# A change to a kernel

A Trainium2 kernel in raw Bass. Each change is traced through the code before it is run; then its result is given, and at the end why.

## The inputs

The reference program's inputs, by name, type and shape:

~~~text
x: float32 [8, 256, 128]
ctx_1024: float32 [8, 512, 128]
mask_BxSxS2_bf0: bool [8, 256, 512]
g_xattn: float32 [1]
g_ffn: float32 [1]
L0_xattn_W_Q: float32 [128, 128]
L0_xattn_W_K: float32 [128, 128]
L0_xattn_W_V: float32 [128, 128]
L0_xattn_W_O: float32 [128, 128]
L0_ffn_Wg: float32 [128, 8]
L0_ffn_W1: float32 [8, 128, 256]
L0_ffn_b1: float32 [8, 256]
L0_ffn_W2: float32 [8, 256, 128]
L0_ffn_b2: float32 [8, 128]
~~~

## The kernel

This version passes the check below. Parts that the changes do not touch are left out, as marked.

~~~python
from contextlib import ExitStack
import concourse.bass as bass
from concourse import mybir
F32 = mybir.dt.float32
BF16 = mybir.dt.bfloat16
U8 = mybir.dt.uint8
U32 = mybir.dt.uint32
I32 = mybir.dt.int32
ALU = mybir.AluOpType
ACT = mybir.ActivationFunctionType
AX_X = mybir.AxisListType.X
P = 128
B = 8
S = 256
S2 = 512
D = 128
H = 16
DK = D // H
QT = S // P
KC = S2 // P
PAIRS = H // 2
E = 8
HC = 2
VW = 32
UNITS = 2 * PAIRS
GROUPS = 4
# ... lines 27 to 46 stand in the diff
        self.n = 2 * r + off
        self.turn = r + off // 2
        self.par = off % 2
        self.first = isinstance(self.n, int) and self.n == 0
# ... lines 51 to 53 left out
def count(batch, per, k):
    return per * batch.n + k
def hold(engine, semaphore, value):
    engine.wait_ge(semaphore, value)
    engine.nop(nofuse=True)
# ... lines 59 to 70 left out
def build(nc, x, ctxT, mask, gates, wqT, wkT, wvT, woT, wg, w1, b1, w2, b2, eye, out):
    with ExitStack() as stack:
        def sb(name, shape, dt):
            return stack.enter_context(nc.sbuf_tensor(name, shape, dt))
# ... lines 75 to 80 left out
        maskb = [sb(f"maskb{p}", [P, QT, S2], BF16) for p in range(2)]
        k_stack = [sb(f"k_stack{p}", [P, PAIRS, S2], BF16) for p in range(2)]
        q_stack = [sb(f"q_stack{p}", [P, PAIRS, S], BF16) for p in range(2)]
        v_sb = [sb(f"v_sb{p}", [P, KC, H, VW], F32) for p in range(2)]
        k_parts = sb("k_parts", [P, 3, S2], BF16)
        q_parts = sb("q_parts", [P, 3, S], BF16)
        k_rest = sb("k_rest", [P, S2], F32)
        q_rest = sb("q_rest", [P, S], F32)
        probs = sb("probs", [P, 2, 4, 2, 2 * S], F32)
        eye_f = sb("eye_f", [P, P], F32)
        eye_b = sb("eye_b", [P, P], BF16)
# ... lines 92 to 96 left out
        w1_sb = sb("w1_sb", [P, E, HC * P], F32)
        w2_sb = sb("w2_sb", [P, E, HC, D], F32)
# ... lines 99 to 101 left out
        gate_t = sb("gate_t", [P, 2], F32)
# ... lines 103 to 111 left out
        xn2T = [sb(f"xn2T{p}", [P, S], F32) for p in range(2)]
        row_max = sb("row_max", [P, QT, 2, PAIRS], F32)
# ... lines 114 to 116 left out
        att_sb = sb("att_sb", [P, 2, S], F32)
        den = sb("den", [P, 16], F32)
        rden = sb("rden", [P, 16], F32)
# ... lines 120 to 126 stand in the diff
        expert_sum = sb("expert_sum", [P, QT], F32)
        expert_inv = sb("expert_inv", [P, QT], F32)
        expert_p = sb("expert_p", [P, QT, E], F32)
        top_p = sb("top_p", [P, QT, 8], F32)
        top_i = sb("top_i", [P, QT, 8], U32)
        top_f = sb("top_f", [P, QT, 2], F32)
# ... lines 133 to 139 stand in the diff
        any_flag = sb("any_flag", [1, 1], I32)
        bank = [stack.enter_context(nc.psum_tensor(f"bank{i}", [P, 512], F32)) for i in range(4, 8)]
# ... lines 142 to 149 stand in the diff
        w_in = sem("w_in")
        mask_in = sem("mask_in")
# ... lines 152 to 155 left out
        q_scratch_out = sem("q_scratch_out")
        k_scratch_out = sem("k_scratch_out")
        stack_in = [[sem(f"stack_in{p}_{half}") for half in range(2)] for p in range(2)]
        neg_max_in = [[sem(f"neg_max_in{p}_{half}") for half in range(2)] for p in range(2)]
        out_done = sem("out_done")
        stack_ones = sem("stack_ones")
        v_filled = sem("v_filled")
        numbers_set = sem("numbers_set")
        eye_b_set = sem("eye_b_set")
        half_set = sem("half_set")
# ... lines 166 to 174 left out
        xnT_ready = sem("xnT_ready")
        q_mm = sem("q_mm")
        k_mm = sem("k_mm")
        v_mm = sem("v_mm")
        q1_ready = sem("q1_ready")
        q_rest_ready = sem("q_rest_ready")
        q_low_ready = sem("q_low_ready")
        k1_ready = sem("k1_ready")
        k_rest_ready = sem("k_rest_ready")
        k_low_ready = sem("k_low_ready")
        v_ready = sem("v_ready")
        maskb_ready = sem("maskb_ready")
        mx_mm = sem("mx_mm")
        mx_read = sem("mx_read")
        neg_max_step = sem("neg_max_step")
        neg_max_mm = sem("neg_max_mm")
        neg_maxT_ready = sem("neg_maxT_ready")
        st_mm = sem("st_mm")
        probs_ready = sem("probs_ready")
        av_mm = sem("av_mm")
        att_ready = sem("att_ready")
        attT_mm = sem("attT_mm")
        den_step = sem("den_step")
        att_n_ready = sem("att_n_ready")
        att_nT_mm = sem("att_nT_mm")
        att_nT_ready = sem("att_nT_ready")
        proj_mm = sem("proj_mm")
        x2_ready = sem("x2_ready")
# ... lines 203 to 205 left out
        xn2T_mm = sem("xn2T_mm")
        xn2T_ready = sem("xn2T_ready")
        logits_mm = sem("logits_mm")
        logits_step = sem("logits_step")
        logits_read = sem("logits_read")
# ... lines 211 to 213 left out
        routeT_mm = sem("routeT_mm")
        routeT_ready = sem("routeT_ready")
        b2_mm = sem("b2_mm")
        acc_set = sem("acc_set")
        h_mm = sem("h_mm")
        h_ready = sem("h_ready")
        y_mm = sem("y_mm")
        acc_step = sem("acc_step")
        out_ready = sem("out_ready")
        block = stack.enter_context(nc.Block())
        @block.sync
        def _(sp):
# ... lines 226 to 232 left out
            def load_mask(n):
                if not n.early:
                    hold(sp, maskb_ready, count(n, 1, -1))
                sp.dma_start(mask_sb[n.par][:, :, :], mask_tiles[:, n.tiles(), :]).then_inc(batch_mask_in[n.par], 16)
            sp.dma_start(x_all[:, 0:QT, :], x_tiles[:, 0:QT, :]).then_inc(x_in, 16)
            for dst, src in ((eye_f, eye), (wq_sb, wqT), (wk_sb, wkT), (wv_sb, wvT)):
                sp.dma_start(dst[:, :], src).then_inc(w_in, 16)
# ... lines 240 to 268 stand in the diff
                    hold(sp, neg_max_in[a.par][half], 16 * MAX_DMAS * a.turn)
                sp.dma_start(max_scratch[a.par, half], neg_maxT[:, :]).then_inc(max_scratch_out, 16)
                hold(sp, max_scratch_out, count(a, 32, 16 * (half + 1)))
                rows = max_scratch[a.par, half].rearrange("(m j i) n -> j m i n", j=2, i=HALF)
                for j in range(2):
                    r0 = 64 * j + QK_ROWS
# ... lines 275 to 297 left out
            for dst, src in ((wo_sb[:, :], woT), (wg_sb[:, :], wg), (w1_sb[:, :, :], w1), (b1_sb[:, :, :], b1),
                             (w2_sb[:, :, :, :], w2), (b2_sb[:, :], b2)):
                sp.dma_start(dst, src).then_inc(ffn_in, 16)
            later_steps(sp, step)
            sp.wait_ge(out_done, 16 * B)
# ... lines 303 to 323 stand in the diff
            def rstd(n, step_sem, dst, ready):
                hold(gp, step_sem, count(n, 5, 5))
                gp.tensor_tensor(dst[:, :], var_eps[:, :], minus_half[:, :], ALU.pow).then_inc(ready, 1)
            def mask_bias(a):
                if not a.early:
                    gp.wait_ge(st_mm, count(a, 2 * UNITS, -2 * UNITS))
                hold(gp, batch_mask_in[a.par], 16 * (a.turn + 1))
                gp.tensor_scalar(maskb[a.par][:, :, :], mask_sb[a.par][:, :, :], MASKED, 1.0, ALU.mult, ALU.mult
                                 ).then_inc(maskb_ready, 1)
# ... lines 333 to 338 stand in the diff
                    low_parts(p, q_parts, q_rest, q_rest_ready, q_low_ready, q_scratch_out)
                if c:
# ... lines 341 to 383 stand in the diff
                if v == 0:
# ... lines 385 to 405 stand in the diff
                for t in range(QT):
                    mm = pe.transpose(out_t[0:M_ROWS * 2 * HALF, t * P:(t + 1) * P],
                                      neg_max_parts[:, t, :, :].rearrange("p m h -> p (m h)"), eye_b[:, :])
                mm.then_inc(neg_max_mm, 1)
            def scores(b, u, masked):
# ... lines 411 to 417 stand in the diff
                        r0, ch = 64 * j, 2 * half + cc
                        rows = QK_ROWS + M_ROWS
                        mm = pe.matmul(st_bank[:, j, cc * S:(cc + 1) * S],
                                       k_stack[b.par][r0:r0 + rows, i, ch * P:(ch + 1) * P],
                                       q_stack[b.par][r0:r0 + rows, i, :], start=True, stop=True, skip_group_check=masked)
                        if masked:
                            for t in range(QT):
                                mm = pe.matmul(st_bank[:, j, cc * S + t * P:cc * S + (t + 1) * P],
                                               maskb[b.par][:, t, ch * P:(ch + 1) * P], eye_b[:, :],
# ... lines 427 to 457 stand in the diff
                        mm = pe.transpose(misc[:, k * P:(k + 1) * P], att_sb[:, gl, t * P:(t + 1) * P], eye_f[:, :])
                mm.then_inc(attT_mm, 1)
# ... lines 460 to 483 stand in the diff
            def gate(c):
                pe.wait_ge(xn2T_ready, count(c, 1, 1))
                for t in range(QT):
# ... lines 487 to 498 stand in the diff
                for t in range(QT):
# ... lines 500 to 570 stand in the diff
            pe.wait_ge(k_rest_ready, 1)
            pe.transpose(misc[0:1, 0:P], any_col[:, :], eye_f[:, :]).then_inc(any_mm, 1)
# ... lines 573 to 579 left out
        def _(act):
            act.wait_ge(ffn_in, 16)
            act.activation(gate_t[:, :], gates_sb[:, :], ACT.Tanh).then_inc(gates_set, 1)
            def copy_xnT(a):
                act.wait_ge(xnT_mm, count(a, 1, 1))
                act.copy(xnT[:, :], misc[:, 0:S]).then_inc(xnT_ready, 1)
# ... lines 586 to 592 stand in the diff
                if a.first:
                    act.wait_ge(v_filled, 4)
                if not a.early:
                    act.wait_ge(av_mm, count(a, 4, -4))
                act.copy(v_sb[a.par][:, :, :, 0:DK].rearrange("p c h d -> p (c h) d"),
                         misc[:, :].rearrange("p (c d) -> p c d", d=DK)).then_inc(v_ready, 1)
# ... lines 599 to 606 left out
            def copy_heads(b, hh):
                act.wait_ge(av_mm, count(b, 4, 2 * hh + 2))
                if not (b.first and hh == 0):
                    act.wait_ge(attT_mm, count(b, 2, hh))
                act.copy(att_sb[:, :, :].rearrange("p g s -> p (g s)"), av_bank[:, :]).then_inc(att_ready, 1)
# ... lines 612 to 614 left out
            def copy_x2T(c):
                act.wait_ge(xn2T_mm, count(c, 1, 1))
                act.copy(xn2T[c.par][:, :], misc[:, 0:S]).then_inc(xn2T_ready, 1)
            def route_exp(c):
                act.wait_ge(logits_read, count(c, 1, 1))
                act.activation(expert_e[:, :, :], logit_d[:, :, :], ACT.Exp).then_inc(expert_e_ready, 1)
            def copy_routeT(c):
                act.wait_ge(routeT_mm, count(c, 1, 1))
# ... lines 623 to 667 stand in the diff
        @block.vector
        def _(dve):
# ... lines 670 to 686 left out
            def rest(a, high, parts, dst, width, low, ready):
                dve.wait_ge(high, count(a, 1, 1))
# ... lines 689 to 698 stand in the diff
                dve.tensor_scalar(neg_max[:, :, :, :], row_max[:, :, :, pairs], LOWEST, -1.0, ALU.max, ALU.mult
                                  ).then_inc(neg_max_step, 1)
                dve.wait_ge(neg_max_step, count(a, 6, 3 * half + 1))
                if not (a.first and half == 0):
                    dve.wait_ge(neg_max_mm, count(a, 2, half))
                src = neg_max[:, :, :, :].rearrange("p t j i -> p t (j i)")
                dve.tensor_copy(neg_max_parts[:, :, 0, :], src).then_inc(neg_max_step, 1)
                dve.wait_ge(neg_max_step, count(a, 6, 3 * half + 2))
                dve.tensor_tensor(neg_max_parts[:, :, 1, :], src, neg_max_parts[:, :, 0, :], ALU.subtract
                                  ).then_inc(neg_max_step, 1)
            def copy_maxT(n, half):
                dve.wait_ge(neg_max_mm, count(n, 2, half + 1))
                if not (n.first and half == 0):
                    dve.wait_ge(max_scratch_out, count(n, 32, 16 * half))
                dve.tensor_copy(neg_maxT[:, :], misc[:, :].bitcast(BF16)[0:M_ROWS * 2 * HALF, 0:S]
                                ).then_inc(neg_maxT_ready, 1)
            def normalise(b, hh):
                dve.wait_ge(attT_mm, count(b, 2, hh + 1))
                heads = misc[:, :].rearrange("p (k w) -> p k w", w=VW)
                dve.tensor_scalar(den[:, :], heads[:, :, DK], 1e-30, None, ALU.max).then_inc(den_step, 1)
                dve.wait_ge(den_step, count(b, 4, 2 * hh + 1))
                dve.reciprocal(rden[:, :], den[:, :]).then_inc(den_step, 1)
                dve.wait_ge(den_step, count(b, 4, 2 * hh + 2))
                if hh == 0 and not b.first:
                    dve.wait_ge(att_nT_mm, count(b, 1, 0))
                half = H // 2
                dve.tensor_tensor(
                    att_n[:, :, hh * 64:(hh + 1) * 64].rearrange("p t (h d) -> p t h d", d=DK),
                    misc[:, :].rearrange("p (t h w) -> p t h w", t=QT, h=half)[:, :, :, 0:DK],
                    rden[:, :].rearrange("p (t h) -> p t h", t=QT).unsqueeze(3).to_broadcast([P, QT, half, DK]),
                    ALU.mult).then_inc(att_n_ready, 1)
# ... lines 730 to 745 left out
            def route(c):
# ... lines 747 to 763 left out
                link(dve.tensor_copy(top_f[:, :, :], top_i[:, :, 0:2]))
                for m in range(2):
# ... lines 766 to 778 stand in the diff
                        dve.wait_ge(acc_set, count(c, 1, 1))
                        dve.wait_ge(route_ready, count(c, 1, 1))
                    else:
# ... lines 782 to 830 stand in the diff
            first_step(step)
            dve.wait_ge(mask_in, 16)
            dve.tensor_reduce(any_col[:, :], mask_all[:, :, :].rearrange("p t k -> p (t k)").bitcast(I32), AX_X, ALU.max
# ... lines 834 to 839 left out
            dve.wait_ge(numbers_set, 1)
            later_steps(dve, step)
def kernel(x, ctx_1024, mask_BxSxS2_bf0, g_xattn, g_ffn, L0_xattn_W_Q, L0_xattn_W_K, L0_xattn_W_V, L0_xattn_W_O,
           L0_ffn_Wg, L0_ffn_W1, L0_ffn_b1, L0_ffn_W2, L0_ffn_b2):
    import numpy as np
# ... lines 845 to 851 stand in the diff
        "mask": np.asarray(mask_BxSxS2_bf0),
        "gates": np.ascontiguousarray(np.broadcast_to(
            np.concatenate([np.asarray(g_xattn), np.asarray(g_ffn)])[None, :], (P, 2))),
# ... lines 855 to 872 left out
~~~

## The check

Each version is built for the chip and then run in the instruction-level simulator with its race detector on. The run must end, and the outputs must be finite and agree with the reference within bounds. A version can fail by a data race, a semaphore race, a deadlock, NaN or inf, wrong values, a read of memory that it has not written, or a refusal by the build. The simulator fills memory that was never written with NaN and refuses most reads of bytes that still belong to an earlier tile.

## Change 1, to the kernel above

~~~diff
--- before.py
+++ after.py
@@ -27,20 +27,23 @@
 SCALE = 1.0 / float(DK) ** 0.5
 EPS = 1e-5
 MASKED = -1e30
+TWO_ONES = 1.0 + 0x3F80 * 2.0 ** -23
 LOWEST = -1e29
-K_PARTS = [0, 0, 0, 1, 1, 2]
-Q_PARTS = [0, 1, 2, 0, 1, 0]
-TERMS = len(K_PARTS)
+Q_RUNS = [(0, 3, 1), (0, 2, 1), (0, 1, 1)]
+K_RUNS = [(0, 1, 3), (1, 1, 2), (2, 1, 1)]
+TERMS = 6
 QK_ROWS = TERMS * DK
 M_ROWS = 2
-STACK_DMAS = 2 * (TERMS + TERMS)
+SCRATCH_DMAS = 2 * len(Q_RUNS)
+STACK_DMAS = 2 * 2
 MAX_DMAS = 2
 HALF = PAIRS // 2
 MX_UNITS = [(i, qt) for i in range(PAIRS) for qt in range(QT)]
-HIDDEN_SLOTS = {9: 0, 11: 1, 13: 2, 15: 3, 1: 4, 3: 5, 5: 6, 7: 7}
-OUT_SLOTS = {13: 0, 1: 1, 5: 2, 8: 3}
-ADD_SLOTS = {14: 0, 2: 1, 6: 2, 9: 3}
-OUT_NEXT = 10
+HIDDEN_SLOTS = {11 + 2 * x: x for x in range(3)}
+LATER_HIDDEN_SLOTS = {2 * x - 5: x for x in range(3, E)}
+OUT_SLOTS = {14: 0}
+LATER_OUT_SLOTS = {2 * x - 2: x for x in range(1, E)}
+ADD_SLOTS = {4 * p + 1: p for p in range(E // 2)}
 ROUTE_STEPS = 9
 class Batch:
     def __init__(self, r, off):
@@ -120,7 +123,7 @@
         att_n = sb("att_n", [P, QT, D], F32)
         att_nT = sb("att_nT", [P, S], F32)
         h_sb = sb("h_sb", [P, 4, HC, S], F32)
-        acc = sb("acc", [P, QT, D], F32)
+        acc = [sb(f"acc{p}", [P, QT, D], F32) for p in range(2)]
         logit_top = sb("logit_top", [P, QT, 8], F32)
         logit_d = sb("logit_d", [P, QT, E], F32)
         expert_e = sb("expert_e", [P, QT, E], F32)
@@ -133,7 +136,7 @@
         is_top = sb("is_top", [P, 2, QT, E], F32)
         chosen = sb("chosen", [P, QT, E], F32)
         expert_no = sb("expert_no", [P, QT, E], F32)
-        route_w = sb("route_w", [P, QT, E], F32)
+        route_w = [sb(f"route_w{p}", [P, QT, E], F32) for p in range(2)]
         route_wT = sb("route_wT", [E, S], F32)
         any_col = sb("any_col", [P, 1], F32)
         any_row = sb("any_row", [1, 1], F32)
@@ -142,8 +145,8 @@
         st_bank = stack.enter_context(nc.psum_tensor("st_bank", [P, 2, 512], F32))
         mx_bank = stack.enter_context(nc.psum_tensor("mx_bank", [P, 2, 512], F32))
         av_bank, h_bank, y_bank, misc = bank
-        k_scratch = nc.dram_tensor("k_scratch", [2, 3, P, S2], BF16, kind="Internal").ap()
-        q_scratch = nc.dram_tensor("q_scratch", [2, 3, P, S], BF16, kind="Internal").ap()
+        k_scratch = nc.dram_tensor("k_scratch", [2, 2, TERMS * DK, PAIRS, S2], BF16, kind="Internal").ap()
+        q_scratch = nc.dram_tensor("q_scratch", [2, 2, TERMS * DK, PAIRS, S], BF16, kind="Internal").ap()
         max_scratch = nc.dram_tensor("max_scratch", [2, 2, M_ROWS * 2 * HALF, S], BF16, kind="Internal").ap()
         x_in = sem("x_in")
         x_rest_in = sem("x_rest_in")
@@ -240,29 +243,35 @@
             sp.dma_start(mask_all[:, :, :], mask_tiles).then_inc(mask_in, 16)
             sp.dma_start(gates_sb[:, :], gates).then_inc(ffn_in, 16)
             sp.dma_start(x_all[:, QT:, :], x_tiles[:, QT:, :]).then_inc(x_rest_in, 16)
-            jobs = ((q_parts, q_scratch, q_stack, Q_PARTS, q1_ready, q_low_ready, q_scratch_out),
-                    (k_parts, k_scratch, k_stack, K_PARTS, k1_ready, k_low_ready, k_scratch_out))
+            jobs = ((q_parts, q_scratch, q_stack, Q_RUNS, q1_ready, q_low_ready, q_scratch_out),
+                    (k_parts, k_scratch, k_stack, K_RUNS, k1_ready, k_low_ready, k_scratch_out))
             def write_scratch(p):
-                for parts, scratch, _, _, high, low, written in jobs:
+                for parts, scratch, _, runs, high, low, written in jobs:
                     hold(sp, high, count(p, 1, 1))
                     hold(sp, low, count(p, 2, 2))
                     if not p.early:
                         hold(sp, stack_in[p.par][1], 16 * STACK_DMAS * p.turn)
-                    sp.dma_start(scratch[p.par].rearrange("t p n -> p t n"), parts[:, :, :]).then_inc(written, 16)
+                    for j in range(2):
+                        t0 = 0
+                        for part, n, copies in runs:
+                            src = parts[64 * j:64 * j + 64, part:part + n, :]
+                            if copies > 1:
+                                src = src.to_broadcast([64, copies, parts.shape[2]])
+                            t1 = t0 + n * copies
+                            dst = scratch[p.par, j, t0 * DK:t1 * DK].rearrange("(t d) i n -> (d i) t n", d=DK)
+                            sp.dma_start(dst, src).then_inc(written, 16)
+                            t0 = t1
             def read_stacks(p, half):
                 if p.early:
                     sp.wait_ge(stack_ones, 2)
                 else:
                     hold(sp, st_mm, count(p, 2 * UNITS, -4 * UNITS + UNITS * (half + 1)))
-                for _, scratch, rows, order, _, _, written in jobs:
-                    hold(sp, written, count(p, 16, 16))
-                    pairs = slice(half * HALF, (half + 1) * HALF)
+                pairs = slice(half * HALF, (half + 1) * HALF)
+                for _, scratch, rows, _, _, _, written in jobs:
+                    hold(sp, written, count(p, 16 * SCRATCH_DMAS, 16 * SCRATCH_DMAS))
                     for j in range(2):
-                        for t, part in enumerate(order):
-                            c0 = 64 * j + DK * HALF * half
-                            src = scratch[p.par, part, c0:c0 + DK * HALF, :].rearrange("(i d) n -> d i n", d=DK)
-                            r0 = 64 * j + DK * t
-                            sp.dma_start(rows[p.par][r0:r0 + DK, pairs, :], src).then_inc(stack_in[p.par][half], 16)
+                        sp.dma_start(rows[p.par][64 * j:64 * j + QK_ROWS, pairs, :], scratch[p.par, j, :, pairs, :]
+                                     ).then_inc(stack_in[p.par][half], 16)
             def max_rows(a, half):
                 hold(sp, neg_maxT_ready, count(a, 2, half + 1))
                 if not a.early:
@@ -303,21 +312,19 @@
         @block.gpsimd
         def _(gp):
             gp.memset(minus_half[:, :], -0.5).then_inc(half_set, 1)
-            for p in range(2):
-                gp.memset(k_stack[p][:, :, :], 1.0).then_inc(stack_ones, 1)
-            gp.iota(expert_no[:, :, :], pattern=[[0, QT], [1, E]], base=0, channel_multiplier=0,
-                    allow_small_or_imprecise_dtypes=True).then_inc(numbers_set, 1)
-            for p in range(2):
-                gp.memset(v_sb[p][:, :, :, :], 0.0).then_inc(v_filled, 1)
-            gp.wait_ge(v_filled, 2)
-            for p in range(2):
-                gp.memset(v_sb[p][:, :, :, DK:DK + 1], 1.0).then_inc(v_filled, 1)
-            gp.wait_ge(w_in, 64)
-            gp.tensor_copy(eye_b[:, :], eye_f[:, :]).then_inc(eye_b_set, 1)
+            gp.wait_ge(half_set, 1)
+            def constants():
+                for p in range(2):
+                    gp.memset(k_stack[p][:, :, :].rearrange("p i n -> p (i n)").bitcast(F32), TWO_ONES
+                              ).then_inc(stack_ones, 1)
+                gp.wait_ge(w_in, 64)
+                gp.tensor_copy(eye_b[:, :], eye_f[:, :]).then_inc(eye_b_set, 1)
+                gp.iota(expert_no[:, :, :], pattern=[[0, QT], [1, E]], base=0, channel_multiplier=0,
+                        allow_small_or_imprecise_dtypes=True).then_inc(numbers_set, 1)
             def low_parts(a, parts, rest, rest_ready, low_ready, written):
                 gp.wait_ge(rest_ready, count(a, 1, 1))
                 if not a.first:
-                    hold(gp, written, count(a, 16, 0))
+                    hold(gp, written, count(a, 16 * SCRATCH_DMAS, 0))
                 gp.tensor_scalar(parts[:, 1, :], rest[:, :], 1.0, 1.0, ALU.mult, ALU.mult).then_inc(low_ready, 1)
                 gp.wait_ge(low_ready, count(a, 2, 1))
                 gp.tensor_tensor(parts[:, 2, :], rest[:, :], parts[:, 1, :], ALU.subtract).then_inc(low_ready, 1)
@@ -333,6 +340,8 @@
             def step(p, a, b, c, d):
                 if p:
                     rstd(p, ln1_step, rstd1, rstd1_ready)
+                if not a and not c:
+                    constants()
                 if a:
                     mask_bias(a)
                 if p:
@@ -341,43 +350,38 @@
                     rstd(c, ln2_step, rstd2, rstd2_ready)
                 if p:
                     low_parts(p, k_parts, k_rest, k_rest_ready, k_low_ready, k_scratch_out)
-            gp.wait_ge(half_set, 1)
             first_step(step)
             later_steps(gp, step)
         @block.tensor
         def _(pe):
-            def transpose_x(p, a, b, c):
+            def transpose_x(p, b):
                 pe.wait_ge(xn_ready, count(p, 1, 1))
                 if p.first:
                     pe.wait_ge(w_in, 64)
-                elif c:
-                    pe.wait_ge(att_n_ready, count(c, 2, 2))
-                elif b:
+                if b:
                     pe.wait_ge(neg_maxT_ready, count(b, 2, 2))
                 for t in range(QT):
                     mm = pe.transpose(misc[:, t * P:(t + 1) * P], xn[:, t, :], eye_f[:, :])
                 mm.then_inc(xnT_mm, 1)
-            def project_q(p, c):
+            def project_q(p):
                 pe.wait_ge(xnT_ready, count(p, 1, 1))
-                if c:
-                    pe.wait_ge(att_nT_ready, count(c, 1, 1))
                 pe.matmul(misc[:, 0:S], wq_sb[:, :], xnT[:, :], start=True, stop=True).then_inc(q_mm, 1)
             def project_k(p, c):
                 pe.wait_ge(ctx_in[p.par], 16 * (p.turn + 1))
                 pe.wait_ge(q_rest_ready, count(p, 1, 1))
                 if c:
-                    pe.wait_ge(x2_ready, count(c, 1, 1))
+                    pe.wait_ge(att_n_ready, count(c, 2, 2))
                 pe.matmul(misc[:, :], wk_sb[:, :], ctx_sb[p.par][:, :], start=True, stop=True).then_inc(k_mm, 1)
             def project_v(a, p, c):
                 if c:
-                    pe.wait_ge(logits_read, count(c, 1, 1))
+                    pe.wait_ge(att_nT_ready, count(c, 1, 1))
                 elif p:
                     pe.wait_ge(k_rest_ready, count(p, 1, 1))
                 for ch in range(KC):
                     mm = pe.matmul(misc[:, ch * P:(ch + 1) * P], ctx_sb[a.par][:, ch * P:(ch + 1) * P], wv_sb[:, :],
                                    start=True, stop=True)
                 mm.then_inc(v_mm, 1)
-            def max_scores(a, v, masked):
+            def max_scores(a, v, masked, spare):
                 i, qt = MX_UNITS[v]
                 if v % (UNITS // 2) == 0:
                     pe.wait_ge(stack_in[a.par][v // (UNITS // 2)], 16 * STACK_DMAS * (a.turn + 1))
@@ -385,21 +389,30 @@
                     if masked:
                         pe.wait_ge(eye_b_set, 1)
                         pe.wait_ge(maskb_ready, count(a, 1, 1))
-                if not (a.first and v == 0):
+                target = st_bank if spare and v % 2 else mx_bank
+                if spare:
+                    if v >= 2:
+                        pe.wait_ge(mx_read, count(a, UNITS, v - 1))
+                else:
                     pe.wait_ge(mx_read, count(a, UNITS, v))
                 for j in range(2):
                     r0 = 64 * j
-                    mm = pe.matmul(mx_bank[:, j, :], q_stack[a.par][r0:r0 + QK_ROWS, i, qt * P:(qt + 1) * P],
+                    mm = pe.matmul(target[:, j, :], q_stack[a.par][r0:r0 + QK_ROWS, i, qt * P:(qt + 1) * P],
                                    k_stack[a.par][r0:r0 + QK_ROWS, i, :], start=True, stop=not masked)
                 if masked:
                     for j in range(2):
-                        mm = pe.matmul(mx_bank[:, j, :], eye_b[:, :], maskb[a.par][:, qt, :], start=False, stop=True)
+                        mm = pe.matmul(target[:, j, :], eye_b[:, :], maskb[a.par][:, qt, :], start=False, stop=True)
                 mm.then_inc(mx_mm, 1)
-            def transpose_max(n, half, c):
+            def transpose_max(n, half, c, d):
                 pe.wait_ge(neg_max_step, count(n, 6, 3 * (half + 1)))
                 if half == 0:
                     pe.wait_ge(eye_b_set, 1)
-                    pe.wait_ge(v_ready, count(n, 1, 1))
+                    if c:
+                        pe.wait_ge(x2_ready, count(c, 1, 1))
+                    else:
+                        pe.wait_ge(v_ready, count(n, 1, 1))
+                elif d:
+                    pe.wait_ge(acc_set, count(d, 1, 1))
                 elif c:
                     pe.wait_ge(att_n_ready, count(c, 2, 1))
                 out_t = misc[:, :].bitcast(BF16)
@@ -411,7 +424,9 @@
                 i, half = divmod(u, 2)
                 if u % (UNITS // 2) == 0:
                     pe.wait_ge(neg_max_in[b.par][u // (UNITS // 2)], 16 * MAX_DMAS * (b.turn + 1))
-                if not (b.first and u == 0):
+                if b.first and u == 0:
+                    pe.wait_ge(mx_read, UNITS)
+                else:
                     pe.wait_ge(probs_ready, count(b, 2 * UNITS, 2 * u))
                 for cc in range(2):
                     for j in range(2):
@@ -427,31 +442,36 @@
                                                start=False, stop=True, skip_group_check=True)
                         if cc == 1:
                             mm.then_inc(st_mm, 1)
-            def values(b, g):
-                pe.wait_ge(probs_ready, count(b, 2 * UNITS, 8 * (g + 1)))
-                if g == 0:
-                    pe.wait_ge(v_ready, count(b, 1, 1))
-                if g % 2 == 0 and not (b.first and g == 0):
-                    pe.wait_ge(att_ready, count(b, 2, g // 2))
-                for ch in range(KC):
-                    for jj in range(4):
-                        unit = 2 * (jj // 2) + ch // 2
-                        cc = ch % 2
-                        mm = pe.matmul(av_bank[VW * jj:VW * (jj + 1), (g % 2) * S:(g % 2 + 1) * S],
-                                       v_sb[b.par][:, ch, 4 * g + jj, :],
-                                       probs[:, g % 2, unit, jj % 2, cc * S:(cc + 1) * S],
-                                       start=(ch == 0), stop=(ch == KC - 1), skip_group_check=True)
-                mm.then_inc(av_mm, 1)
-            def transpose_heads(n, hh, a, b, c):
+            def values(b, g, ch):
+                if ch == 0:
+                    pe.wait_ge(probs_ready, count(b, 2 * UNITS, 8 * (g + 1)))
+                    if g == 0:
+                        pe.wait_ge(v_ready, count(b, 1, 1))
+                    if g % 2 == 0 and not (b.first and g == 0):
+                        pe.wait_ge(att_ready, count(b, 2, g // 2))
+                for jj in range(4):
+                    unit = 2 * (jj // 2) + ch // 2
+                    cc = ch % 2
+                    mm = pe.matmul(av_bank[VW * jj:VW * (jj + 1), (g % 2) * S:(g % 2 + 1) * S],
+                                   v_sb[b.par][:, ch, 4 * g + jj, :],
+                                   probs[:, g % 2, unit, jj % 2, cc * S:(cc + 1) * S],
+                                   start=(ch == 0), stop=(ch == KC - 1), skip_group_check=True)
+                if ch == KC - 1:
+                    mm.then_inc(av_mm, 1)
+            def transpose_heads(n, hh, p, a, b, c, d):
                 pe.wait_ge(att_ready, count(n, 2, hh + 1))
-                if hh == 1 and b:
-                    pe.wait_ge(neg_maxT_ready, count(b, 2, 2))
                 if hh == 1:
-                    pe.wait_ge(att_n_ready, count(n, 2, 1))
-                if hh == 0 and c:
-                    pe.wait_ge(acc_set, count(c, 1, 1))
-                if hh == 0 and a:
-                    pe.wait_ge(neg_maxT_ready, count(a, 2, 1))
+                    if p:
+                        pe.wait_ge(q_rest_ready, count(p, 1, 1))
+                    elif b:
+                        pe.wait_ge(neg_maxT_ready, count(b, 2, 2))
+                    elif d:
+                        pe.wait_ge(acc_set, count(d, 1, 1))
+                else:
+                    if c:
+                        pe.wait_ge(logits_read, count(c, 1, 1))
+                    elif a:
+                        pe.wait_ge(neg_maxT_ready, count(a, 2, 1))
                 for t in range(QT):
                     for gl in range(2):
                         k = 2 * t + gl
@@ -460,24 +480,24 @@
             def transpose_normed(c, p):
                 pe.wait_ge(att_n_ready, count(c, 2, 2))
                 if p:
-                    pe.wait_ge(xnT_ready, count(p, 1, 1))
+                    pe.wait_ge(k_rest_ready, count(p, 1, 1))
                 for t in range(QT):
                     mm = pe.transpose(misc[:, t * P:(t + 1) * P], att_n[:, t, :], eye_f[:, :])
                 mm.then_inc(att_nT_mm, 1)
-            def project_out(c, p):
+            def project_out(c, a):
                 pe.wait_ge(att_nT_ready, count(c, 1, 1))
                 if c.first:
                     pe.wait_ge(ffn_in, 16 * 7)
-                if p:
-                    pe.wait_ge(q_rest_ready, count(p, 1, 1))
+                if a:
+                    pe.wait_ge(v_ready, count(a, 1, 1))
                 for t in range(QT):
                     mm = pe.matmul(misc[:, t * P:(t + 1) * P], att_nT[:, t * P:(t + 1) * P], wo_sb[:, :],
                                    start=True, stop=True)
                 mm.then_inc(proj_mm, 1)
-            def transpose_x2(c, p):
+            def transpose_x2(c, a):
                 pe.wait_ge(xn2_ready, count(c, 1, 1))
-                if p:
-                    pe.wait_ge(k_rest_ready, count(p, 1, 1))
+                if a:
+                    pe.wait_ge(neg_maxT_ready, count(a, 2, 1))
                 for t in range(QT):
                     mm = pe.transpose(misc[:, t * P:(t + 1) * P], xn2[:, t, :], eye_f[:, :])
                 mm.then_inc(xn2T_mm, 1)
@@ -487,12 +507,12 @@
                     mm = pe.matmul(misc[:, t * E:(t + 1) * E], xn2T[c.par][:, t * P:(t + 1) * P], wg_sb[:, :],
                                    start=True, stop=True)
                 mm.then_inc(logits_mm, 1)
-            def transpose_route(c, a):
+            def transpose_route(c, b):
                 pe.wait_ge(route_ready, count(c, 1, 1))
-                if a:
-                    pe.wait_ge(neg_maxT_ready, count(a, 2, 1))
-                for t in range(QT):
-                    mm = pe.transpose(misc[0:E, t * P:(t + 1) * P], route_w[:, t, :], eye_f[:, :])
+                if b:
+                    pe.wait_ge(att_n_ready, count(b, 2, 1))
+                for t in range(QT):
+                    mm = pe.transpose(misc[0:E, t * P:(t + 1) * P], route_w[c.par][:, t, :], eye_f[:, :])
                 mm.then_inc(routeT_mm, 1)
             def bias2(c):
                 pe.wait_ge(routeT_ready, count(c, 1, 1))
@@ -500,71 +520,77 @@
                     mm = pe.matmul(misc[:, t * P:(t + 1) * P], route_wT[:, t * P:(t + 1) * P], b2_sb[:, :],
                                    start=True, stop=True)
                 mm.then_inc(b2_mm, 1)
-            def hidden(c, x_):
-                if not (c.first and x_ == 0):
-                    pe.wait_ge(h_ready, count(c, 2 * E, 2 * x_))
+            def hidden(n, x_, spare):
+                if spare:
+                    bank_x = mx_bank[:, x_ % 2, :]
+                    pe.wait_ge(mx_read, B * UNITS)
+                    pe.wait_ge(h_ready, count(n, 2 * E, 2 * x_ - 2))
+                else:
+                    bank_x = h_bank[:, :]
+                    if not (n.first and x_ == 0):
+                        pe.wait_ge(h_ready, count(n, 2 * E, 2 * x_))
                 for ch in range(HC):
-                    mm = pe.matmul(h_bank[:, ch * S:(ch + 1) * S], w1_sb[:, x_, ch * P:(ch + 1) * P], xn2T[c.par][:, :],
-                                   start=True, stop=True)
+                    mm = pe.matmul(bank_x[:, ch * S:(ch + 1) * S], w1_sb[:, x_, ch * P:(ch + 1) * P],
+                                   xn2T[n.par][:, :], start=True, stop=True)
                 mm.then_inc(h_mm, 1)
-            def expert_out(c, p):
-                pe.wait_ge(h_ready, count(c, 2 * E, 4 * p + 4))
-                if not (c.first and p == 0):
-                    pe.wait_ge(acc_step, count(c, 2 * E, 4 * p))
-                for el in range(2):
-                    for t in range(QT):
-                        k = 2 * el + t
-                        for ch in range(HC):
-                            mm = pe.matmul(y_bank[:, k * P:(k + 1) * P],
-                                           h_sb[:, (2 * p + el) % 4, ch, t * P:(t + 1) * P],
-                                           w2_sb[:, 2 * p + el, ch, :], start=(ch == 0), stop=(ch == HC - 1))
+            def expert_out(n, x_):
+                pe.wait_ge(h_ready, count(n, 2 * E, 2 * x_ + 2))
+                el = x_ % 2
+                if el == 0 and not (n.first and x_ == 0):
+                    pe.wait_ge(acc_step, count(n, 2 * E, 2 * x_))
+                for t in range(QT):
+                    k = 2 * el + t
+                    for ch in range(HC):
+                        mm = pe.matmul(y_bank[:, k * P:(k + 1) * P], h_sb[:, x_ % 4, ch, t * P:(t + 1) * P],
+                                       w2_sb[:, x_, ch, :], start=(ch == 0), stop=(ch == HC - 1))
                 mm.then_inc(y_mm, 1)
             def step_of(masked):
                 def step(p, a, b, c, d):
                     for slot in range(UNITS):
-                        late = slot < UNITS // 2
-                        x_batch = d if late else c
                         if b:
                             scores(b, slot, masked)
-                        if slot == 0:
-                            if c:
-                                values(c, 3)
-                            if b:
-                                transpose_max(b, 1, c)
-                        if c and slot == 1:
-                            transpose_heads(c, 1, a, b, None)
-                        if p and slot == 2:
-                            transpose_x(p, a, b, c)
-                        if c and slot == 3:
+                        if a:
+                            max_scores(a, slot, masked, spare=not b)
+                        if slot < 4 and c:
+                            values(c, 3, slot)
+                        if slot >= 4 and b:
+                            values(b, slot // 4 - 1, slot % 4)
+                        if c and slot in HIDDEN_SLOTS:
+                            hidden(c, HIDDEN_SLOTS[slot], spare=not a)
+                        if d and slot in LATER_HIDDEN_SLOTS:
+                            hidden(d, LATER_HIDDEN_SLOTS[slot], spare=not a)
+                        if c and slot in OUT_SLOTS:
+                            expert_out(c, OUT_SLOTS[slot])
+                        if d and slot in LATER_OUT_SLOTS:
+                            expert_out(d, LATER_OUT_SLOTS[slot])
+                        if b and slot == 0:
+                            transpose_max(b, 1, c, d)
+                        if p and slot == 1:
+                            transpose_x(p, b)
+                        if p and slot == 3:
+                            project_q(p)
+                        if c and slot == 4:
+                            transpose_heads(c, 1, p, a, b, None, d)
+                        if p and slot == 5:
+                            project_k(p, c)
+                        if c and slot == 6:
                             transpose_normed(c, p)
-                        if p and slot == 4:
-                            project_q(p, c)
-                        if c and slot == 5:
-                            project_out(c, p)
-                        if p and slot == 6:
-                            project_k(p, c)
-                        if c and slot == 7:
-                            transpose_x2(c, p)
-                        if a:
-                            max_scores(a, slot, masked)
+                        if a and slot == 7:
+                            project_v(a, p, c)
                         if c and slot == 8:
+                            project_out(c, a)
+                        if a and slot == 9:
+                            transpose_max(a, 0, c, None)
+                        if c and slot == 10:
+                            transpose_x2(c, a)
+                        if c and slot == 11:
                             gate(c)
-                        if a and slot == 9:
-                            project_v(a, p, c)
-                        if a and slot == 10:
-                            transpose_max(a, 0, c)
-                        if c and slot == 11:
-                            transpose_route(c, a)
-                        if c and slot == 12:
+                        if b and slot == 12:
+                            transpose_heads(b, 0, None, a, None, c, None)
+                        if c and slot == 14:
+                            transpose_route(c, b)
+                        if c and slot == 15:
                             bias2(c)
-                        if b and slot == 13:
-                            transpose_heads(b, 0, a, None, c)
-                        if b and slot in (5, 9, 13):
-                            values(b, (slot - 5) // 4)
-                        if slot in OUT_SLOTS and (c if slot > OUT_NEXT else d):
-                            expert_out(c if slot > OUT_NEXT else d, OUT_SLOTS[slot])
-                        if x_batch and slot in HIDDEN_SLOTS:
-                            hidden(x_batch, HIDDEN_SLOTS[slot])
                 return step
             first_step(step_of(False))
             pe.wait_ge(any_col_set, 1)
@@ -586,7 +612,7 @@
             def high_part(a, mm, written, parts, width, ready):
                 act.wait_ge(mm, count(a, 1, 1))
                 if not a.first:
-                    act.wait_ge(written, count(a, 16, 0))
+                    act.wait_ge(written, count(a, 16 * SCRATCH_DMAS, 0))
                 act.copy(parts[:, 0, :], misc[:, 0:width]).then_inc(ready, 1)
             def copy_v(a):
                 act.wait_ge(v_mm, count(a, 1, 1))
@@ -623,45 +649,45 @@
                 act.copy(route_wT[:, :], misc[0:E, 0:S]).then_inc(routeT_ready, 1)
             def set_acc(c):
                 act.wait_ge(b2_mm, count(c, 1, 1))
-                if not c.first:
-                    act.wait_ge(out_ready, count(c, 1, 0))
-                act.copy(acc[:, :, :].rearrange("p t d -> p (t d)"), misc[:, 0:S]).then_inc(acc_set, 1)
-            def relu(c, x_):
-                if x_ % 2 == 0 and not (c.first and x_ < 4):
-                    act.wait_ge(y_mm, count(c, 4, x_ // 2 - 1))
-                act.wait_ge(h_mm, count(c, E, x_ + 1))
+                act.copy(acc[c.par][:, :, :].rearrange("p t d -> p (t d)"), misc[:, 0:S]).then_inc(acc_set, 1)
+            def relu(n, x_, spare):
+                bank_x = mx_bank[:, x_ % 2, :] if spare else h_bank[:, :]
+                if not (n.first and x_ < 4):
+                    act.wait_ge(y_mm, count(n, E, x_ - 3))
+                act.wait_ge(h_mm, count(n, E, x_ + 1))
                 for ch in range(HC):
-                    act.activation(h_sb[:, x_ % 4, ch, :], h_bank[:, ch * S:(ch + 1) * S], ACT.Relu,
+                    act.activation(h_sb[:, x_ % 4, ch, :], bank_x[:, ch * S:(ch + 1) * S], ACT.Relu,
                                    bias=b1_sb[:, x_, ch:ch + 1]).then_inc(h_ready, 1)
             def step(p, a, b, c, d):
                 for slot in range(UNITS):
-                    x_batch = d if slot < UNITS // 2 else c
                     if b:
                         exps(b, slot)
-                    if c and slot == 0:
+                    if c and slot == 3:
                         copy_heads(c, 1)
-                    if p and slot == 2:
+                    if b and slot == 11:
+                        copy_heads(b, 0)
+                    if c and slot in HIDDEN_SLOTS:
+                        relu(c, HIDDEN_SLOTS[slot], spare=not a)
+                    if d and slot in LATER_HIDDEN_SLOTS:
+                        relu(d, LATER_HIDDEN_SLOTS[slot], spare=not a)
+                    if p and slot == 1:
                         copy_xnT(p)
-                    if c and slot == 3:
+                    if p and slot == 3:
+                        high_part(p, q_mm, q_scratch_out, q_parts, S, q1_ready)
+                    if p and slot == 5:
+                        high_part(p, k_mm, k_scratch_out, k_parts, S2, k1_ready)
+                    if c and slot == 6:
                         copy_normed(c)
-                    if p and slot == 4:
-                        high_part(p, q_mm, q_scratch_out, q_parts, S, q1_ready)
-                    if p and slot == 6:
-                        high_part(p, k_mm, k_scratch_out, k_parts, S2, k1_ready)
-                    if c and slot == 7:
+                    if a and slot == 7:
+                        copy_v(a)
+                    if c and slot == 10:
                         copy_x2T(c)
-                    if c and slot == 8:
+                    if c and slot == 12:
                         route_exp(c)
-                    if a and slot == 9:
-                        copy_v(a)
-                    if b and slot == 10:
-                        copy_heads(b, 0)
-                    if c and slot == 11:
+                    if c and slot == 14:
                         copy_routeT(c)
-                    if c and slot == 12:
+                    if c and slot == 15:
                         set_acc(c)
-                    if x_batch and slot in HIDDEN_SLOTS:
-                        relu(x_batch, HIDDEN_SLOTS[slot])
             first_step(step)
             act.wait_ge(ffn_in, 16 * 7)
             later_steps(act, step)
@@ -689,10 +715,11 @@
                 if not a.first:
                     dve.wait_ge(low, count(a, 2, 0))
                 dve.tensor_tensor(dst[:, :], misc[:, 0:width], parts[:, 0, :], ALU.subtract).then_inc(ready, 1)
-            def reduce_max(a, v):
+            def reduce_max(a, v, spare):
                 i, qt = MX_UNITS[v]
+                source = st_bank if spare and v % 2 else mx_bank
                 dve.wait_ge(mx_mm, count(a, UNITS, v + 1))
-                dve.tensor_reduce(row_max[:, qt, :, i], mx_bank[:, :, :], AX_X, ALU.max).then_inc(mx_read, 1)
+                dve.tensor_reduce(row_max[:, qt, :, i], source[:, :, :], AX_X, ALU.max).then_inc(mx_read, 1)
             def negate_max(a, half):
                 dve.wait_ge(mx_read, count(a, UNITS, UNITS // 2 * (half + 1)))
                 pairs = slice(half * HALF, (half + 1) * HALF)
@@ -766,13 +793,11 @@
                     link(dve.tensor_tensor(is_top[:, m, :, :], expert_no[:, :, :],
                                            top_f[:, :, m:m + 1].to_broadcast([P, QT, E]), ALU.is_equal), m == 1)
                 link(dve.tensor_tensor(chosen[:, :, :], is_top[:, 0, :, :], is_top[:, 1, :, :], ALU.add))
-                if not c.first:
-                    dve.wait_ge(routeT_mm, count(c, 1, 0))
                 assert k[0] == ROUTE_STEPS
-                dve.tensor_tensor(route_w[:, :, :], chosen[:, :, :], expert_p[:, :, :], ALU.mult
+                dve.tensor_tensor(route_w[c.par][:, :, :], chosen[:, :, :], expert_p[:, :, :], ALU.mult
                                   ).then_inc(route_ready, 1)
             def add_experts(c, p):
-                dve.wait_ge(y_mm, count(c, 4, p + 1))
+                dve.wait_ge(y_mm, count(c, E, 2 * p + 2))
                 for el in range(2):
                     x_ = 2 * p + el
                     if x_ == 0:
@@ -782,49 +807,55 @@
                         dve.wait_ge(acc_step, count(c, 2 * E, 2 * x_))
                     for t in range(QT):
                         k = 2 * el + t
-                        dve.scalar_tensor_tensor(out=acc[:, t, :], in0=y_bank[:, k * P:(k + 1) * P],
-                                                 scalar=route_w[:, t, x_:x_ + 1], in1=acc[:, t, :],
+                        dve.scalar_tensor_tensor(out=acc[c.par][:, t, :], in0=y_bank[:, k * P:(k + 1) * P],
+                                                 scalar=route_w[c.par][:, t, x_:x_ + 1], in1=acc[c.par][:, t, :],
                                                  op0=ALU.mult, op1=ALU.add).then_inc(acc_step, 1)
             def finish(d):
                 dve.wait_ge(acc_step, count(d, 2 * E, 2 * E))
                 xt = x_all[:, d.tiles(), :]
-                dve.scalar_tensor_tensor(out=xt, in0=acc[:, :, :], scalar=gate_t[:, 1:2], in1=xt,
+                dve.scalar_tensor_tensor(out=xt, in0=acc[d.par][:, :, :], scalar=gate_t[:, 1:2], in1=xt,
                                          op0=ALU.mult, op1=ALU.add).then_inc(out_ready, 1)
             def step(p, a, b, c, d):
                 for slot in range(UNITS):
-                    if b and slot == 0:
-                        copy_maxT(b, 1)
                     if p and slot == 0:
                         statistics(p, ln1_step)
                     if p and slot == 1:
                         layernorm(p, rstd1_ready, rstd1, xn, xnT_mm, xn_ready)
-                    if c and slot == 1:
+                    if not a and not c and slot == 1:
+                        for q in range(2):
+                            dve.memset(v_sb[q][:, :, :, :], 0.0).then_inc(v_filled, 1)
+                        dve.wait_ge(v_filled, 2)
+                        for q in range(2):
+                            dve.memset(v_sb[q][:, :, :, DK:DK + 1], 1.0).then_inc(v_filled, 1)
+                    if a:
+                        reduce_max(a, slot, spare=not b)
+                    if b and slot == 0:
+                        copy_maxT(b, 1)
+                    if d and slot in ADD_SLOTS:
+                        add_experts(d, ADD_SLOTS[slot])
+                    if p and slot == 3:
+                        rest(p, q1_ready, q_parts, q_rest, S, q_low_ready, q_rest_ready)
+                    if c and slot == 4:
                         normalise(c, 1)
-                    if p and slot == 4:
-                        rest(p, q1_ready, q_parts, q_rest, S, q_low_ready, q_rest_ready)
-                    if c and slot == 5:
+                    if p and slot == 5:
+                        rest(p, k1_ready, k_parts, k_rest, S2, k_low_ready, k_rest_ready)
+                    if a and slot == 7:
+                        negate_max(a, 0)
+                    if c and slot == 8:
                         residual(c)
                         statistics(c, ln2_step)
-                    if p and slot == 6:
-                        rest(p, k1_ready, k_parts, k_rest, S2, k_low_ready, k_rest_ready)
-                    if c and slot == 6:
+                    if a and slot == 9:
+                        copy_maxT(a, 0)
+                    if c and slot == 9:
                         layernorm(c, rstd2_ready, rstd2, xn2, xn2T_mm, xn2_ready)
-                    if a:
-                        reduce_max(a, slot)
-                    if a and slot == 8:
-                        negate_max(a, 0)
-                    if c and slot == 8:
+                    if c and slot == 11:
                         logits(c)
-                    if slot in ADD_SLOTS and (c if slot > OUT_NEXT else d):
-                        add_experts(c if slot > OUT_NEXT else d, ADD_SLOTS[slot])
-                    if d and slot == 9:
+                    if b and slot == 12:
+                        normalise(b, 0)
+                    if c and slot == 12:
+                        route(c)
+                    if d and slot == 13:
                         finish(d)
-                    if c and slot == 9:
-                        route(c)
-                    if a and slot == 10:
-                        copy_maxT(a, 0)
-                    if b and slot == 13:
-                        normalise(b, 0)
                     if a and slot == 15:
                         negate_max(a, 1)
             dve.wait_ge(x_in, 16)
@@ -845,7 +876,7 @@
     import concourse.bacc as bacc
     from concourse.bass_utils import run_bass_kernel_spmd
     def pair_order(w):
-        return np.ascontiguousarray(np.asarray(w).T.reshape(D, PAIRS, 2, DK).transpose(0, 2, 1, 3).reshape(D, D))
+        return np.ascontiguousarray(np.asarray(w).T.reshape(D, PAIRS, 2, DK).transpose(0, 2, 3, 1).reshape(D, D))
     arrays = {
         "x": np.asarray(x),
         "ctxT": np.ascontiguousarray(np.asarray(ctx_1024).transpose(0, 2, 1)),
~~~

### Trace

**1. Inventory, in diff order.**
- Constants: TWO_ONES, run lists for the stacks, SCRATCH_DMAS = 6, STACK_DMAS = 4, new slot tables.
- `acc` and `route_w` become two buffers by parity. k_scratch and q_scratch get layout [2, 2, 48, PAIRS, n].
- SP: six scratch writes per batch and tensor, and two stack reads per tensor and half.
- GpSimd: `constants()` moves into `step`, and the v_sb fills leave. The `written` counts become 96 per batch.
- PE: a new misc chain, `st_bank` as spare in max_scores, mx_bank as spare in hidden, `values` split by ch, one y_mm per expert.
- ACT: the same slots, and set_acc loses its out_ready wait.
- DVE: v_sb memsets inside `step`, new slots, route loses its routeT_mm wait.
- Host: pair_order puts d before i.

**2. Scratch and stacks.** Does the new layout hold the same terms? Partition 64j + 8d + i comes from `transpose(0, 2, 3, 1)`. The target `(t d) i n -> (d i) t n` has d stride 8n and i stride n, so 64 merged rows match. Q runs give 0,1,2,0,1,0 and K runs give 0,0,0,1,1,2, as before. Three runs times two j is 6, so the wait for 96 is the full total. Reads: 2 tensors × 2 j = 4 per half, so 64 per turn. An SBUF source may repeat in a DMA. The two sides agree.

**3. TWO_ONES.** 1.0 is 0x3F800000. Adding 0x3F80 units of 2^-23 gives 0x3F803F80, two bf16 ones. The bitcast view has 2048 words. It is exact in fp32.

**4. misc chain, full step.** Order on PE:
- slot 0 max(b,1), waits acc_set(d);
- slot 1 x(p), waits neg_maxT_ready(b,2);
- slot 3 q, waits xnT_ready;
- slot 4 heads(c,1), waits q_rest_ready;
- slot 5 k, waits att_n_ready(c,2);
- slot 6 normed, waits k_rest_ready;
- slot 7 v, waits att_nT_ready;
- slot 8 out, waits v_ready;
- slot 9 max(a,0), waits x2_ready;
- slot 10 x2, waits neg_maxT_ready(a,1);
- slot 11 gate, waits xn2T_ready;
- slot 12 heads(b,0), waits logits_read;
- slot 14 route, waits att_n_ready(b,1);
- slot 15 bias2, waits routeT_ready.

Each wait names the last reader of the previous use. With c and no d (batch 0 as c), slot 0 waits att_n_ready(c,1), the last reader then. With neither, DVE's neg_max_step increment at slot 15 follows copy_maxT at slot 9 on a strict FIFO queue.

**5. Does the new order deadlock?** Slot 3: PE issues values(c,3,3) before project_q, and ACT takes copy_heads(c,1) before high_part, so both advance. Slot 4: normalise needs attT_mm of PE slot 4, which needs q_rest_ready of DVE slot 3. Slot 9: transpose_max(a,0) needs x2_ready of DVE slot 8, from proj_mm of PE slot 8, which needs v_ready of ACT slot 7. Slot 11: values(b,1,3) precedes ACT copy_heads(b,0), then PE slot 12. mask_bias follows rstd(p), whose statistics come first in DVE slot 0. No cycle appears in the printed lines.

**6. Spare banks.** For a = 0, b absent: v = 0 uses mx, v = 1 uses st, v = 2 waits mx_read ≥ 1, v = 15 waits ≥ 14. Each names the reader of two units ago. The first scores waits mx_read ≥ 16. In hidden, x = 3 uses mx half 1 after h_ready of 4, x = 4 uses half 0 after 6, and x = 0 waits the previous batch's x = 6. `mx_read, B * UNITS` = 128 comes before. These are ordered.

**7. Experts.** c runs x = 0,1,2 at slots 11, 13, 15; d runs 3..7 at 1, 3, 5, 7, 9. Outs are x = 0 at 14, then 1..7 at 0, 2, ..., 12. Adds at 1, 5, 9, 13 wait y_mm of 2, 4, 6, 8. relu x = 4 waits y_mm 1, which frees h_sb slot 0. y_bank x = 2 waits acc_step 4. All counts agree.

**8. Removed waits.** Can set_acc(c) overwrite acc still read by finish(c−2)? finish ran on DVE a step earlier, before route(c) increments route_ready, which leads to routeT, b2_mm and set_acc. That orders it. route_w has the same parity: transpose_route(c−2) precedes logits_mm(c) on PE, which route depends on.

**9. When do the moved constants run?** The guard is `if not a and not c: constants()`. The counts make a, b, c, d the batches p−1 to p−4: read_stacks(p) waits for the scores of p−2, and x_batch shows experts continuing for d after c. In the opening step only p exists, so the guard is true as intended. What of the tail? Batch 7 is c in step 10; its experts 3..7 and `finish(d)` need one more step with d = 7. There p = a = b = c = None, so the guard is true again. The bodies of first_step and later_steps are left out, but finish is called only for d, so a step with d = 7 must exist, and no batch 8 can be c.

**10. What the second run writes.** GpSimd refills both k_stacks, copies eye_b and runs iota on `expert_no`. Its waits are `w_in` ≥ 64, met since the start, and nothing else.
- k_stack and eye_b: the last PE readers are scores of batch 7 in step 9. GpSimd's previous wait, ln2_step of batch 7 in step 10, follows from probs, av and proj, so these reads are ordered.
- expert_no: DVE reads it in `route(c)` of batch 7, step 10 slot 12, by `tensor_tensor(is_top..., expert_no..., ALU.is_equal)`. ln2_step was raised at slot 8, before that read. After rstd, GpSimd has no wait on logits, route_ready or anything later. So the iota write and the DVE read are unordered. The two memsets take time, but time is not an order. The values rewritten are the same, which does not remove the conflicting access.

**11. The same guard on DVE.** `if not a and not c and slot == 1` refills v_sb in step 11. values(7,3) is already finished through the attT chain. The wait v_filled ≥ 2 is now met by the old 4, so it no longer separates the zero fills from the writes of column DK. That is a second weak place, on one queue; the refilled data is not used afterwards.

**12. Weighing.** Layout, counts, misc chain and the spare banks hold. The repeated `constants()` in the last step leaves the iota into expert_no unordered with route's read of batch 7. A detector that follows semaphores should report that as a data race; values and termination look sound. The residual doubt is the hidden step driver, and whether the detector judges by order or by overlap in time.

Verdict before the run: it fails with a data race (chance of passing: 24 in 100).

### Result

The version failed with a data race.

~~~text
RaceCondition: Single-core race (core 0)
READ(xn2T0) without proper synchronization with prior op WRITE(xn2T0) which is Activation instruction #74, but this READ is only synchronized with Activation instructions through #73.
Prior Instruction I-6370 : ACT TensorCopy wait:S[xn2T_mm]>=1 out=[dt.float32@xn2T0_set:[[256, 128], [1, 256]]] in=[dt.float32@bank7_set:[[512, 128], [1, 256]]]  update:S[xn2T_ready]++1
Current Instruction I-4470 :  PE Matmult out=[dt.float32@bank5_set:[[512, 128], [1, 256]]] in=[dt.float32@xn2T0_set:[[256, 128], [1, 256]], dt.float32@w1_sb_set:[[2048, 128], [1, 128]]] start_tensor_calc=True stop_tensor_calc=True tile_size=(128, 128) tile_position=(0, 0) 
~~~

## Trying a fix

The message says that a PE matmul from xn2T0 and w1_sb into bank5 (h_bank) knows ACT only through #73, while copy_x2T's write of xn2T0 is #74. HIDDEN_SLOTS now begins at 11, and step calls hidden(c, 0) before gate(c) in that slot. The only xn2T_ready wait stands in gate; transpose_x2 at slot 10 only starts the copy. For batch 0, hidden(c, 0) skips even its h_ready wait. Previously gate came at slot 8, before hidden at 9. The repair must order the first hidden read of every batch after the copy. A wait for x_ == 0 inside hidden covers both banks and leaves the issue order alone. Apart from this message, steps 10 and 11 found another missing order, from the repeated guard; both guards are mended too.

~~~diff
--- before.py
+++ after.py
@@ -341,5 +341,5 @@
                 if p:
                     rstd(p, ln1_step, rstd1, rstd1_ready)
-                if not a and not c:
+                if p and not a and not c:
                     constants()
                 if a:
@@ -522,4 +522,6 @@
                 mm.then_inc(b2_mm, 1)
             def hidden(n, x_, spare):
+                if x_ == 0:
+                    pe.wait_ge(xn2T_ready, count(n, 1, 1))
                 if spare:
                     bank_x = mx_bank[:, x_ % 2, :]
@@ -822,5 +824,5 @@
                     if p and slot == 1:
                         layernorm(p, rstd1_ready, rstd1, xn, xnT_mm, xn_ready)
-                    if not a and not c and slot == 1:
+                    if p and not a and not c and slot == 1:
                         for q in range(2):
                             dve.memset(v_sb[q][:, :, :, :], 0.0).then_inc(v_filled, 1)
~~~

PE waits for the count n + 1 before expert 0, and later experts follow on the same queue. ACT can supply it: copy_x2T is at slot 10, before relu at 11, and transpose_x2 is already issued, so no cycle arises. Requiring p keeps the initial fills in the opening step and removes them from the tail. The remaining risk is the left-out step driver or a later fault hidden by this early stop. Chance of passing: 77 in 100.

The patched version passed the check.

The run confirms that the patched version passes; on a chip it was not run. The new wait cures the reported fault: expert 0 no longer reads `xn2T` before the copy, and only its freedom to start earlier is given up. Moving `gate(c)` ahead of the `hidden` calls in slot 11 would also do. No run tested the two guard hunks alone, and their need rests on the left-out step driver.

## Why change 1 failed

The deciding rule is in the Trainium skill: engines run independently and are ordered only by semaphores, so a reader needs, ahead of it on its own queue, a wait that can be met only after its producer on another engine has completed, whether directly or through a chain of other waits. Before the change, the wait in `gate(c)`, one slot earlier, covered every expert through PE order. A chip could read unwritten or old `xn2T` too. How often was not measured.

The trace in hindsight. The outcome was reached by a wrong cause: steps 9, 10 and 12 blamed the repeated `constants()` and `expert_no`. The reported race is met while batch 0 is `c`, long before that tail. Step 4 listed "slot 11 gate, waits xn2T_ready" but not `hidden(c, 0)` ahead of it, and step 7 checked only slots and counts. Step 12 is false in "values and termination look sound": values can be wrong, since expert 0 can read `xn2T` before its write.

Step 9 rests on the left-out step driver. The message neither confirms nor refutes the `expert_no` conflict. In the patched version both guards also ask for `p`, so by step 9's reading of the tail neither that conflict nor the `v_sb` refill of step 11 remains. That fault alone was not run.

To carry over. When slots of a software pipeline are renumbered, list every reader of a buffer in issue order on its engine and check that the one holding the wait, here `gate`, still comes before the others, including inside one slot, or that a reader moved ahead of it is ordered after the write by another wait.
